# A change to a kernel

A Trainium2 kernel in raw Bass. Each change is traced through the code before it is run; then its result is given, and at the end why.

## The inputs

From the reference program:

~~~python
kernel_name = 'mk_adj_preln_d1_adj_1024_ce7db2'
_drawn_inputs = setup_inputs
def setup_inputs(seed: int = 0):
    np.random.seed(seed)
    _w = jnp.asarray
    def _rec_inputs():
        import jax
        import jax.numpy as jnp
        _gk = jax.random.key(seed)
        x = -0.0003929 + 0.9999 * jax.random.normal(jax.random.fold_in(_gk, 1), (32, 512, 1024), jnp.float32)
        _w = (1.0 + jnp.arange(512, dtype=jnp.float32)) ** -0.5
        _w = _w / _w.mean()
        _pij = jnp.clip(0.0078125 * _w[:, None] * _w[None, :], 0.0, 1.0)
        _a = jax.random.uniform(jax.random.fold_in(_gk, 2), (512, 512)) < _pij
        _a = jnp.logical_or(_a, jnp.swapaxes(_a, -1, -2))
        _a = jnp.logical_or(_a, jnp.eye(512, dtype=bool))
        _af = _a.astype(jnp.float32)
        _af = _af * jax.random.uniform(jax.random.fold_in(_gk, 3), (512, 512), jnp.float32, 0.05, 0.198159)
        adj = _af
        return x, adj
    x, adj = _rec_inputs()
    def _L0_gnn_setup():
        import jax, jax.numpy as jnp
        import numpy as np
        NEG_SLOPE = 0.01
        key = jax.random.key(seed)
        k1, k2, k3, k4, k5 = jax.random.split(key, 5)
        B, C, N, O = (32, 512, 1024, 512)
        x = jax.random.normal(k1, (B, C, N), dtype=jnp.float32)
        wq = jax.random.normal(k2, (C,), dtype=jnp.float32) * (1.0 / np.sqrt(C))
        wk = jax.random.normal(k3, (C,), dtype=jnp.float32) * (1.0 / np.sqrt(C))
        wm = jax.random.normal(k4, (O, C), dtype=jnp.float32) * (1.0 / np.sqrt(C))
        bm = jax.random.normal(k5, (O,), dtype=jnp.float32) * 0.01
        return {'x': x, 'wq': wq, 'wk': wk, 'wm': wm, 'bm': bm}
    _L0_gnn_all = _L0_gnn_setup()
    _L0_gnn_in = {k: v for k, v in _L0_gnn_all.items() if k in ('wq', 'wk', 'bm', )}
    del _L0_gnn_all
    return {
        "x": x,
        "adj": adj,
        "L0_gnn_wq": _L0_gnn_in["wq"],
        "L0_gnn_wk": _L0_gnn_in["wk"],
        "L0_gnn_bm": _L0_gnn_in["bm"],
    }
def setup_inputs(seed=0):
    import zlib
    import numpy as np
    out = dict(_drawn_inputs(seed))
    spreads = {}
    factors = {'L0_gnn_wq': 8.0, 'L0_gnn_wk': 8.0, 'L0_gnn_bm': 6.631}
    for name, (base, spread) in spreads.items():
        noise = np.random.default_rng([zlib.crc32(name.encode()), seed]).standard_normal(out[name].shape)
        drawn = base * np.exp(spread * noise) if base else spread * noise
        out[name] = jnp.asarray(drawn.astype(out[name].dtype))
    for name, factor in factors.items():
        out[name] = (out[name] * factor).astype(out[name].dtype)
    return out
~~~

## The kernel

This version passes the check below. Parts that the changes do not touch are left out, as marked.

~~~python
from contextlib import ExitStack
import concourse.bass as bass
from concourse import mybir
F32 = mybir.dt.float32
F16 = mybir.dt.float16
I32 = mybir.dt.int32
ALU = mybir.AluOpType
ACT = mybir.ActivationFunctionType
AX = mybir.AxisListType
P = 128
H_SCALE = 2.0 ** 10
P_SCALE = 2.0 ** 15
V_BITS = 2.0 ** 9
Q_BITS = 2.0 ** 12
EPS = 1e-5
LEAK = 0.01
NEWTON = 3
RATIO_CAP = 80.0
def gnn_layer(nc, x, adj, wq, wk, bm, out):
    B, C, N = x.shape
    O = adj.shape[0]
    CT, NT, OT = C // P, N // P, O // P
    HALF = N // 2
    U = 2 * OT
    G = 2 * NT
    RING = 3
    OH = O // 2
    QK = 2
    MIX = 4
    assert C == O == 512 and HALF == 512 and B % 2 == 0 and B >= 8
    PAIRS = B // 2 - 1
    with ExitStack() as ctx:
        def sb(name, shape, dt=F32):
            return ctx.enter_context(nc.sbuf_tensor(name, shape, dt))
        def bank(name):
            return ctx.enter_context(nc.psum_tensor(name, [P, 512], F32))
        def sem(name):
            return ctx.enter_context(nc.semaphore(name))
# ... lines 39 to 46 left out
        ab_row = sb("ab_row", [P, 2, N])
        den_row = sb("den_row", [P, 2, N])
# ... lines 49 to 54 left out
        ident = sb("ident", [P, P])
# ... lines 56 to 84 left out
        cols = sb("cols", [P, 2, 3, NT])
        den_part = sb("den_part", [P, 2, NT])
        den = sb("den", [P, NT])
        ab_pad = sb("ab_pad", [P, P])
        ab_col = ab_pad[:, 0:2 * NT].rearrange("p (r t) -> p r t", r=2)
        ab_t = sb("ab_t", [2 * NT, P])
        den_dram = nc.dram_tensor("den_rows", (2, P, NT), F32, kind="Internal").ap()
        ab_dram = nc.dram_tensor("ab_rows", (2, NT, P), F32, kind="Internal").ap()
        pair = [ctx.enter_context(nc.psum_tensor(f"pair{i}", [P, 2, 512], F32)) for i in range(2)]
        mix = [pair[i // 2][:, i % 2, :] for i in range(MIX)]
        ring = [bank(f"p_ring{i}") for i in range(RING)]
# ... lines 96 to 130 left out
        s_h32f = sem("first_h32_upper_channels")
        s_hlo = sem("h_split")
        s_qk = sem("first_qk_done")
        s_qf = sem("first_qk_copied")
        s_qc = sem("q_chain")
        s_qmT = sem("qmax_spread")
        s_exp = sem("exponentials")
        s_dw = sem("den_rows_written")
        s_dr = sem("den_rows_loaded")
        s_dn = sem("denominator_chain")
        s_aw = sem("ab_rows_written")
        s_ar = [sem(f"ab_rows_loaded_{i}") for i in range(2)]
        s_az = sem("ab_pad_zeroed")
        s_aT = sem("ab_transposed")
        s_at = sem("ab_rows_copied")
        s_lk = sem("leak_ready")
        s_p = sem("weight_ready")
        s_phi = sem("p_hi_ready")
        s_plo = sem("p_lo_ready")
        s_v = sem("v_psum_done")
        s_vhi = sem("v_hi_ready")
        s_vlo = [sem(f"v_split_{i}") for i in range(4)]
        s_acc = sem("unit_accumulated")
        s_y = [sem(f"relu_done_{i}") for i in range(2)]
        s_add = sem("unit_finished")
        s_st = [sem(f"stored_{k}") for k in range(U)]
        def nxt(b, by=1):
            j = b[1] + by
            return (b[0] + j // 2, j % 2)
        def at(b, batch):
            return isinstance(b[0], int) and b == batch
        def cnt(b, per, n):
            return b[0] * (2 * per) + (b[1] * per + n)
        def wait(eng, semaphore, value):
            if not (isinstance(value, int) and value <= 0):
                eng.wait_ge(semaphore, value)
        first, second = (0, 0), (0, 1)
        LN_OPS = 3 + 3 * NEWTON + 2 + 1
        Q_OPS = 7
        DEN_PARTS = 2
        DEN_LEN = N // DEN_PARTS
        D_OPS = NT * DEN_PARTS + 3
        block = ctx.enter_context(nc.Block())
        @block.sync
        def _(sp):
            def channels(b, c):
                return x[b[0] * 2 + b[1], c * P:(c + 1) * P, :]
            def load_x(b, c):
                wait(sp, s_h32, cnt(b, CT, c + 1 - CT))
                sp.dma_start(xs[:, c, :], channels(b, c)).then_inc(s_x[c], 16)
            def tile_of(tensor, b, k):
                hf, ot = divmod(k, OT)
                return tensor[b[0] * 2 + b[1], ot * P:(ot + 1) * P, hf * HALF:(hf + 1) * HALF]
            def load_residual(b, k):
                wait(sp, s_st[k], cnt(b, 16, 0))
                sp.dma_start(res[:, k, :], tile_of(x, b, k)).then_inc(s_xr[k], 16)
            def store(b, k):
                sp.wait_ge(s_add, cnt(b, U, k + 1))
                sp.dma_start(tile_of(out, b, k), res[:, k, :]).then_inc(s_st[k], 16)
            def write_den_rows(b):
                sp.wait_ge(s_exp, cnt(b, 2, 1))
                with nc.allow_non_contiguous_dma(reason="8 floats per partition and row"):
                    sp.dma_start(den_dram.rearrange("r p t -> p r t"), cols[:, b[1], 0:2, :]).then_inc(s_dw, 16)
            def load_den_rows(b):
                sp.wait_ge(s_dw, cnt(b, 16, 16))
                sp.dma_start(den_row[:, :, :].rearrange("p r n -> p (r n)"),
                             den_dram.rearrange("r p t -> (r p t)").partition_broadcast(P)).then_inc(s_dr, 16)
            def write_ab_rows(b):
                sp.wait_ge(s_at, cnt(b, 1, 1))
                sp.dma_start(ab_dram.rearrange("r t p -> (r t) p"), ab_t[:, :]).then_inc(s_aw, 16)
            def load_ab_rows(b):
                sp.wait_ge(s_aw, cnt(b, 16, 16))
                for hf in range(2):
                    nodes = slice(hf * HALF, (hf + 1) * HALF)
                    sp.dma_start(ab_row[:, :, nodes],
                                 ab_dram.rearrange("r t p -> r (t p)")[:, nodes].partition_broadcast(P)).then_inc(s_ar[hf], 16)
            for c in range(CT):
                sp.dma_start(xs[:, c, :], channels(first, c)).then_inc(s_x[c], 16)
            for ot in range(OT):
                sp.dma_start(wm_nat[:, ot, :], adj[ot * P:(ot + 1) * P, :]).then_inc(s_w[ot], 16)
            for c in range(CT):
                sp.dma_start(x_second[:, c, :], channels(second, c)).then_inc(s_x1[c], 16)
# ... lines 213 to 220 left out
            load_ab_rows(first)
            def period(b, one, two, three):
                if one:
                    write_den_rows(nxt(b))
                    load_den_rows(nxt(b))
                store(b, 0)
                for k in range(1, U):
                    if one and k == 4:
                        write_ab_rows(nxt(b))
                        load_ab_rows(nxt(b))
                    store(b, k)
                    if one:
                        load_residual(nxt(b), k - 1)
                    if three and k == 4:
                        for c in range(CT):
                            load_x(nxt(b, 3), c)
                if one:
                    load_residual(nxt(b), U - 1)
# ... lines 239 to 250 left out
        def _(pe):
            def transposed_weights():
                pe.wait_ge(s_id, 2)
                for ot in range(OT):
                    pe.wait_ge(s_wm[ot // 2], ot % 2 + 1)
                    for ct in range(CT):
                        mm = pe.transpose(wmT_ps[ct][:, ot * P:(ot + 1) * P],
                                          wm_nat[:, ot, ct * P:(ct + 1) * P], ident[:, :])
                        if ot == OT - 1:
                            mm.then_inc(s_wt, 1)
            def weight_columns():
                pe.wait_ge(s_id, 2)
                pe.wait_ge(s_wp, 1)
                pe.wait_ge(s_wv, 16 * 2)
                pe.transpose(wqkT_ps, wqk_pad[:, :], ident[:, :]).then_inc(s_wqT, 1)
            def weight_sums():
                pe.wait_ge(s_on, 1)
                pe.wait_ge(s_abs, 2)
                pe.matmul(sums_ps, ones[:, :], wqk_part[:, :], start=True, stop=True).then_inc(s_ws, 1)
            def first_qk(nt, lower):
                nodes = slice(nt * P, (nt + 1) * P)
                for ct in range(CT):
                    w_hi, w_lo = wmT_hi[:, ct, 0, OH:], wmT_lo[:, ct, 0, OH:]
                    if lower:
                        mm = pe.matmul(qk_lo_ps[:, nt, :], h_lo[:, 0, ct, nodes], w_hi, start=(ct == 0), stop=(ct == CT - 1))
                    else:
                        pe.matmul(qk_ps[:, nt, :], h_hi[:, 0, ct, nodes], w_hi, start=(ct == 0), stop=False)
                        mm = pe.matmul(qk_ps[:, nt, :], h_hi[:, 0, ct, nodes], w_lo, start=False, stop=(ct == CT - 1))
                return mm
            def first_pass(nt, ct, h, w, start=False, stop=False, done=False):
                for half in range(2):
                    mm = pe.matmul(pair[nt % 2][:, half, 0:OH], h[:, 0, ct, nt * P:(nt + 1) * P], w[:, ct, half, 0:OH],
                                   start=start, stop=stop)
                    if done:
                        mm.then_inc(s_v, 1)
            def first_tiles():
                for ct in range(CT):
# ... lines 288 to 291 left out
                for nt in range(NT):
                    mm = first_qk(nt, False)
                mm.then_inc(s_qk, 1)
                for ct in range(CT):
                    pe.wait_ge(s_wl, ct + 1)
                    first_pass(0, ct, h_hi, wmT_lo)
                for ct in range(CT):
                    first_pass(1, ct, h_hi, wmT_hi, start=(ct == 0))
                pe.wait_ge(s_hlo, CT)
                for nt in range(NT):
                    mm = first_qk(nt, True)
                mm.then_inc(s_qk, 1)
                for ct in range(CT):
                    first_pass(0, ct, h_lo, wmT_hi, stop=(ct == CT - 1), done=(ct == CT - 1))
# ... lines 306 to 308 left out
                for ct in range(CT):
                    first_pass(1, ct, h_lo, wmT_hi, stop=(ct == CT - 1), done=(ct == CT - 1))
            def second_pass(nt, ct, h, w, start=False, stop=False, done=False):
                for half, cols_of in enumerate((OH + QK, OH)):
                    mm = pe.matmul(pair[nt % 2][:, half, 0:cols_of], h[:, 1, ct, nt * P:(nt + 1) * P], w[:, ct, half, 0:cols_of],
                                   start=start, stop=stop)
                    if done:
                        mm.then_inc(s_v, 1)
            def second_tiles():
                for nt in range(2):
                    for half in range(2):
                        pe.wait_ge(s_vlo[2 * nt + half], NT // 2)
                    for ct in range(CT):
                        pe.wait_ge(s_hhi, CT + ct + 1)
                        second_pass(nt, ct, h_hi, wmT_hi, start=(ct == 0))
                        second_pass(nt, ct, h_hi, wmT_lo)
                for nt in range(2):
                    for ct in range(CT):
                        pe.wait_ge(s_hlo, CT + ct + 1)
                        second_pass(nt, ct, h_lo, wmT_hi, stop=(ct == CT - 1), done=(ct == CT - 1))
            def spread_qmax(b):
                pe.wait_ge(s_qc, cnt(b, Q_OPS, 3))
                pe.transpose(qmax_ps, qmax_p[:, 0:1].to_broadcast([P, P]), ident[:, :]).then_inc(s_qmT, 1)
            def transpose_ab(b):
                if at(b, first):
                    pe.wait_ge(s_az, 1)
                pe.wait_ge(s_dn, cnt(b, D_OPS, D_OPS))
                pe.transpose(ab_ps, ab_pad[:, :], ident[:, :]).then_inc(s_aT, 1)
            def v_tile(b, nt):
                if nt == 0:
                    pe.wait_ge(s_hlo, cnt(b, CT, CT))
                ps, nodes = pair[nt % 2], slice(nt * P, (nt + 1) * P)
                for half, cols_of in enumerate((OH + QK, OH)):
                    if nt < 2:
                        wait(pe, s_y[half], cnt(b, U // 2, nt + 3 - U))
                    else:
                        pe.wait_ge(s_vlo[2 * (nt % 2) + half], cnt(b, NT // 2, nt // 2))
                    for ct in range(CT):
                        hi, lo = h_hi[:, b[1], ct, nodes], h_lo[:, b[1], ct, nodes]
                        bank, w_hi, w_lo = ps[:, half, 0:cols_of], wmT_hi[:, ct, half, 0:cols_of], wmT_lo[:, ct, half, 0:cols_of]
                        pe.matmul(bank, hi, w_hi, start=(ct == 0), stop=False)
                        pe.matmul(bank, hi, w_lo, start=False, stop=False)
                        mm = pe.matmul(bank, lo, w_hi, start=False, stop=(ct == CT - 1))
                    mm.then_inc(s_v, 1)
            def unit(b, k, one, two):
                hf, ot = divmod(k, OT)
                if k >= MIX:
# ... lines 356 to 361 left out
                for nt in range(NT):
# ... lines 363 to 369 left out
                    if ot == 0:
                        pe.wait_ge(s_plo, cnt(b, G, NT * hf + nt + 1))
                    pe.matmul(ps[:, :], v_hi[:, b[1], nt, chans], p_hi[:, hf, nt, :], start=(nt == 0), stop=False)
                    pe.matmul(ps[:, :], v_hi[:, b[1], nt, chans], p_lo[:, hf, nt, :], start=False, stop=False)
                    mm = pe.matmul(ps[:, :], v_lo[:, b[1], nt, chans], p_hi[:, hf, nt, :],
                                   start=False, stop=(nt == NT - 1))
                mm.then_inc(s_acc, 1)
            def v_phase(b):
                for nt in range(NT):
                    v_tile(b, nt)
            def period(b, one, two):
                for k in range(U):
                    unit(b, k, one, two)
                if two:
                    v_phase(nxt(b, 2))
            weight_columns()
            weight_sums()
            transposed_weights()
            first_tiles()
            for nt in range(2, NT):
                v_tile(first, nt)
            second_tiles()
            for nt in range(2, NT):
                if nt == 3:
                    transpose_ab(first)
                v_tile(second, nt)
            period((0, 0), True, True)
            period((0, 1), True, True)
            with pe.Fori(1, PAIRS) as i:
                period((i, 0), True, True)
                period((i, 1), True, True)
            period((PAIRS, 0), True, False)
            period((PAIRS, 1), False, False)
        @block.scalar
        def _(act):
            def load_weights():
                act.wait_ge(s_wp, 1)
                for i, w in enumerate((wq, wk)):
                    act.dma_start(wqk_pad[i * CT:(i + 1) * CT, :], w.rearrange("(t p) -> t p", p=P)).then_inc(s_wv, 16)
            def load_bias():
                with nc.allow_non_contiguous_dma(reason="512 biases, once"):
                    act.dma_start(bias_o[:, :], bm.rearrange("(t p) -> p t", p=P)).then_inc(s_bl, 16)
            def absolute_sums():
                act.wait_ge(s_wqT, 1)
                act.activation(wqk_col[:, :, :], wqkT_ps[:, 0:2 * CT].rearrange("p (i t) -> p i t", i=2), ACT.Copy).then_inc(s_wcp, 1)
                for i in range(2):
                    act.activation(scrap_wqk[:, i, :], wqkT_ps[:, i * CT:(i + 1) * CT], ACT.Abs,
                                   accum_out=wqk_part[:, i:i + 1]).then_inc(s_abs, 1)
                for ot in range(OT):
                    act.wait_ge(s_w[ot], 16)
                    act.activation(scrap_wm[:, ot, :], wm_nat[:, ot, :], ACT.Abs,
                                   accum_out=rows[:, ot:ot + 1]).then_inc(s_abs, 1)
                load_bias()
            def weights_upper():
                for ct in range(CT):
                    act.wait_ge(s_wt, ct + 1)
                    act.activation(wmT_hi[:, ct, :, 0:OH], wmT_ps[ct].rearrange("p (h o) -> p h o", h=2), ACT.Copy).then_inc(s_wh, 1)
            def h_upper(b, ct):
                if ct == 0:
                    act.wait_ge(s_ln, cnt(b, LN_OPS, LN_OPS))
                    wait(act, s_v, cnt(b, 2 * NT, -2 * NT))
                src = x_second if at(b, second) else xs
                act.activation(h_hi[:, b[1], ct, :], src[:, ct, :], ACT.Relu, bias=ln_shift[:, b[1], ct:ct + 1],
                               scale=ln_scale[:, b[1], ct:ct + 1]).then_inc(s_hhi, 1)
            def h_full(b, ct):
                wait(act, s_hlo, cnt(b, CT, ct - 1))
                src = x_second if at(b, second) else xs
                act.activation(h32[:, ct % 2, :], src[:, ct, :], ACT.Relu, bias=ln_shift[:, b[1], ct:ct + 1],
                               scale=ln_scale[:, b[1], ct:ct + 1]).then_inc(s_h32, 1)
            def h_full_first(ct):
                act.activation(ab_row[:, ct - 2, :], xs[:, ct, :], ACT.Relu, bias=ln_shift[:, 0, ct:ct + 1],
                               scale=ln_scale[:, 0, ct:ct + 1]).then_inc(s_h32f, 1)
            def second_mean(i):
                act.wait_ge(s_x1[2 + i], 16)
                act.activation(p_scrap[:, 0, i, :], x_second[:, 2 + i, :], ACT.Copy, accum_out=sums[:, i, 0:1]).then_inc(s_mm, 1)
                act.wait_ge(s_mm, 2 * i + 1)
                act.activation(minus_mean[:, i:i + 1], sums[:, i, 0:1], ACT.Copy, scale=-1.0 / N).then_inc(s_mm, 1)
            def second_square(i):
                act.wait_ge(s_mm, 2 * i + 2)
                act.activation(p_scrap[:, 1, i, :], x_second[:, 2 + i, :], ACT.Square, bias=minus_mean[:, i:i + 1],
                               accum_out=sums[:, i, 1:2]).then_inc(s_mo, 1)
            def exponentials(b):
                act.wait_ge(s_qc, cnt(b, Q_OPS, Q_OPS))
                act.activation(cols[:, b[1], 0:2, :], logs[:, 0:2, :], ACT.Exp).then_inc(s_exp, 1)
                act.activation(cols[:, b[1], 2, :], logs[:, 2, :], ACT.Exp, scale=1.0 - LEAK).then_inc(s_exp, 1)
            def leak(b, t):
                hf, nt = divmod(t, NT)
                if nt == 0:
                    act.wait_ge(s_ar[hf], cnt(b, 16, 16))
                if t == 0:
                    act.wait_ge(s_exp, cnt(b, 2, 1))
                wait(act, s_plo, cnt(b, G, t - RING + 1 if t >= RING else 0))
                act.activation(ring[t % RING][:, :], ab_row[:, 1, hf * HALF:(hf + 1) * HALF], ACT.Copy,
                               scale=cols[:, b[1], 1, nt:nt + 1]).then_inc(s_lk, 1)
            def p_upper(b, t):
                hf, nt = divmod(t, NT)
                act.wait_ge(s_p, cnt(b, G, t + 1))
                if nt == 0:
                    wait(act, s_acc, cnt(b, U, OT * (hf + 1) - U))
                act.activation(p_hi[:, hf, nt, :], ring[t % RING][:, :], ACT.Copy, scale=P_SCALE).then_inc(s_phi, 1)
            def v_upper(b, nt):
                for half in range(2):
                    act.wait_ge(s_v, cnt(b, 2 * NT, 2 * nt + half + 1))
                    bank = pair[nt % 2][:, half, :]
                    if half == 0 and not at(b, first):
                        act.activation(qk4[:, nt, :], bank[:, OH:OH + QK], ACT.Copy)
                    act.activation(v_hi[:, b[1], nt, half * OH:(half + 1) * OH], bank[:, 0:OH], ACT.Copy,
                                   scale=1.0 / H_SCALE).then_inc(s_vhi, 1)
            def relu(b, k):
                hf, ot = divmod(k, OT)
                if k == 0 and at(b, first):
                    act.wait_ge(s_un, 2)
                    act.wait_ge(s_bl, 16)
                act.wait_ge(s_acc, cnt(b, U, k + 1))
                wait(act, s_add, cnt(b, U, k - 1))
                act.activation(y[:, k % 2, :], mix[k % MIX][:, :], ACT.Relu, bias=bias_o[:, ot:ot + 1],
                               scale=unscale_o[:, ot:ot + 1]).then_inc(s_y[k % 2], 1)
            def period(b, one, two):
                h = nxt(b, 2)
                leak(b, NT)
                leak(b, NT + 1)
                for nt in range(NT):
                    p_upper(b, NT + nt)
                    if nt < NT - 2:
                        leak(b, NT + nt + 2)
                    if one and nt == 1:
                        exponentials(nxt(b))
                    if nt == 5:
                        relu(b, 0)
                if two:
                    h_upper(h, 0)
                    h_full(h, 0)
                relu(b, 1)
                if two:
                    h_upper(h, 1)
                    h_full(h, 1)
                relu(b, 2)
                if two:
                    h_upper(h, 2)
                    h_upper(h, 3)
                relu(b, 3)
                if two:
                    h_full(h, 2)
                    h_full(h, 3)
                relu(b, 4)
                if one:
                    n = nxt(b)
                    if at(b, first):
                        relu(b, 5)
                        relu(b, 6)
                    leak(n, 0)
                    leak(n, 1)
                    if at(b, first):
                        relu(b, 7)
                    for nt in range(NT):
                        p_upper(n, nt)
                        if nt < NT - 2:
                            leak(n, nt + 2)
                        if nt == 0 and not at(b, first):
                            relu(b, 5)
                        if nt == (1 if two else 3) and not at(b, first):
                            relu(b, 6)
                        if nt == (3 if two else 5) and not at(b, first):
                            relu(b, 7)
                        if two and nt in ((2, 4) if at(b, first) else (4, 6)):
                            v_upper(h, (nt - 2) // 2 if at(b, first) else nt // 2 - 2)
                else:
                    relu(b, 5)
                    relu(b, 6)
                    relu(b, 7)
                if two:
                    for nt in range(2, NT):
                        v_upper(h, nt)
            load_weights()
            absolute_sums()
            for ct in range(CT):
                h_upper(first, ct)
            weights_upper()
            h_full_first(2)
            h_full_first(3)
            second_mean(0)
            second_square(0)
            second_mean(1)
            v_upper(first, 0)
            second_square(1)
            exponentials(first)
            v_upper(first, 1)
            v_upper(first, 2)
            v_upper(first, 3)
            h_upper(second, 0)
            v_upper(first, 4)
            h_full(second, 0)
            h_upper(second, 1)
            v_upper(first, 5)
            h_full(second, 1)
            v_upper(first, 6)
            h_upper(second, 2)
            v_upper(first, 7)
            h_upper(second, 3)
            h_full(second, 2)
            h_full(second, 3)
            for nt in range(5):
                v_upper(second, nt)
            act.wait_ge(s_mo, 2)
            leak(first, 0)
            leak(first, 1)
            for nt in range(NT):
                p_upper(first, nt)
                if nt in (0, 2, 4):
                    v_upper(second, 5 + nt // 2)
                if nt < NT - 2:
                    leak(first, nt + 2)
            period((0, 0), True, True)
            period((0, 1), True, True)
            with act.Fori(1, PAIRS) as i:
                period((i, 0), True, True)
                period((i, 1), True, True)
            period((PAIRS, 0), True, False)
            period((PAIRS, 1), False, False)
        @block.vector
        def _(dve):
            def weight_sums_bounded():
                dve.wait_ge(s_abs, OT + 2)
                dve.wait_ge(s_ws, 1)
                dve.tensor_scalar(rows[:, 0:OT], rows[:, 0:OT], 1e-25, 1e30, ALU.max, ALU.min).then_inc(s_su, 1)
                dve.tensor_scalar(rows[:, OT:], sums_ps, 1e-25, 1e30, ALU.max, ALU.min).then_inc(s_su, 1)
            def weight_powers():
                dve.wait_ge(s_su, 2)
                dve.tensor_scalar(pow2[:, :].bitcast(I32), rows[:, :].bitcast(I32), 0x7F800000, None,
                                  ALU.bitwise_and).then_inc(s_su, 1)
            def weight_inverses():
                dve.wait_ge(s_su, 3)
                dve.reciprocal(inv2[:, :], pow2[:, :]).then_inc(s_su, 1)
            def weights_lower(ct):
                dve.wait_ge(s_wh, ct + 1)
                dve.tensor_tensor(wmT_lo[:, ct, :, 0:OH], wmT_ps[ct].rearrange("p (h o) -> p h o", h=2),
                                  wmT_hi[:, ct, :, 0:OH], ALU.subtract).then_inc(s_wl, 1)
            def statistics(b, ct):
                if at(b, second):
                    src = x_second
                    dve.wait_ge(s_x1[ct], 16)
                else:
                    src = xs
                    dve.wait_ge(s_x[ct], 16 if at(b, first) else cnt(b, 16, 0))
                for s in range(2):
                    ins = dve.bn_stats(stats[:, ct, s, :], src[:, ct, s * HALF:(s + 1) * HALF])
                if ct == (1 if at(b, second) else CT - 1):
                    ins.then_inc(s_ln, 1)
            def normaliser_step(b, n):
                dve.wait_ge(s_ln, cnt(b, LN_OPS, n + 1))
                newton, part = divmod(n - 3, 3)
                if n == 0:
                    dve.memset(half_y2[:, :], 0.0)
                    if at(b, second):
                        dve.wait_ge(s_mo, 2)
                        dve.tensor_scalar(moments[:, 2:, :], sums[:, :, :], 1.0 / N, None, ALU.mult)
                    for ct in range(2 if at(b, second) else CT):
                        ins = dve.bn_aggr(moments[:, ct, :], stats[:, ct, :, :].rearrange("p s j -> p (s j)"))
                elif n == 1:
                    ins = dve.tensor_scalar(var_eps[:, :], moments[:, :, 1], EPS, None, ALU.add)
                elif n == 2:
                    ins = dve.tensor_scalar(rstd[:, :].bitcast(I32), var_eps[:, :].bitcast(I32), -0.5, float(0x5F3759DF),
                                            ALU.mult, ALU.add)
                elif newton < NEWTON and part == 0:
                    ins = dve.scalar_tensor_tensor(out=half_y2[:, :], in0=rstd[:, :], scalar=-0.5, in1=rstd[:, :],
                                                   op0=ALU.mult, op1=ALU.mult)
                elif newton < NEWTON and part == 1:
                    ins = dve.tensor_tensor(t_y[:, :], half_y2[:, :], var_eps[:, :], ALU.mult)
                elif newton < NEWTON:
                    ins = dve.scalar_tensor_tensor(out=rstd[:, :], in0=t_y[:, :], scalar=1.5, in1=rstd[:, :],
                                                   op0=ALU.add, op1=ALU.mult)
                elif part == 0:
                    ins = dve.tensor_scalar(ln_scale[:, b[1], :], rstd[:, :], H_SCALE, None, ALU.mult)
                else:
                    ins = dve.scalar_tensor_tensor(out=ln_shift[:, b[1], :], in0=moments[:, :, 0], scalar=-H_SCALE,
                                                   in1=rstd[:, :], op0=ALU.mult, op1=ALU.mult)
                ins.then_inc(s_ln, 1)
            def normaliser(b, steps=range(LN_OPS - 1)):
                for n in steps:
                    normaliser_step(b, n)
            def h_full_first(ct):
                dve.wait_ge(s_ln, LN_OPS)
                dve.tensor_scalar(h32[:, ct, :], xs[:, ct, :], ln_scale[:, 0, ct:ct + 1],
                                  ln_shift[:, 0, ct:ct + 1], ALU.mult, ALU.add).then_inc(s_h32, 2)
            def h_lower_first(ct):
                dve.wait_ge(s_hhi, ct + 1)
                if ct < 2:
                    src = h32[:, ct, :]
                    dve.wait_ge(s_h32, 2 * (ct + 1))
                else:
                    src = ab_row[:, ct - 2, :]
                    dve.wait_ge(s_h32f, ct - 1)
                dve.scalar_tensor_tensor(out=h_lo[:, 0, ct, :], in0=src, scalar=0.0,
                                         in1=h_hi[:, 0, ct, :], op0=ALU.max, op1=ALU.subtract).then_inc(s_hlo, 1)
            def copy_ab(b):
                dve.wait_ge(s_aT, cnt(b, 1, 1))
                dve.tensor_copy(ab_t[:, :], ab_ps[0:2 * NT, :]).then_inc(s_at, 1)
            def h_lower(b, ct):
                dve.wait_ge(s_hhi, cnt(b, CT, ct + 1))
                dve.wait_ge(s_h32, cnt(b, CT, ct + 1))
                dve.tensor_tensor(h_lo[:, b[1], ct, :], h32[:, ct % 2, :], h_hi[:, b[1], ct, :],
                                  ALU.subtract).then_inc(s_hlo, 1)
            def q_link(b, n, ins):
                ins.then_inc(s_qc, 1)
                dve.wait_ge(s_qc, cnt(b, Q_OPS, n))
            def q_head(b):
                if at(b, first):
                    dve.wait_ge(s_qk, 2)
                    dve.tensor_copy(qk4[:, :, :], qk_ps).then_inc(s_qf, 1)
                    dve.wait_ge(s_qf, 1)
                    dve.tensor_tensor(qk4[:, :, :], qk4[:, :, :], qk_lo_ps, ALU.add).then_inc(s_qf, 1)
                    dve.wait_ge(s_qf, 2)
                    dve.wait_ge(s_un, 1)
                else:
                    dve.wait_ge(s_vhi, cnt(b, 2 * NT, 2 * NT))
                q_link(b, 1, dve.tensor_scalar(qk[:, 0, :], qk4[:, :, 0], unscale_q[:, 0:1], None, ALU.mult))
                dve.tensor_scalar(qk[:, 1, :], qk4[:, :, 1], unscale_q[:, 1:2], None, ALU.mult).then_inc(s_qc, 1)
                dve.tensor_reduce(qmax_p[:, :], qk[:, 0, :], AX.X, ALU.max).then_inc(s_qc, 1)
            def q_tail(b):
                dve.wait_ge(s_qmT, cnt(b, 1, 1))
                q_link(b, 4, dve.tensor_reduce(qmax[:, :], qmax_ps, AX.X, ALU.max))
                dve.tensor_scalar(logs[:, 0, :], qk[:, 0, :], qmax[:, 0:1], None, ALU.subtract).then_inc(s_qc, 1)
                dve.tensor_scalar(logs[:, 1, :], qk[:, 0, :], qmax[:, 0:1], LEAK, ALU.subtract,
                                  ALU.mult).then_inc(s_qc, 1)
                dve.tensor_scalar(logs[:, 2, :], qk[:, 1, :], qmax[:, 0:1], RATIO_CAP, ALU.add,
                                  ALU.min).then_inc(s_qc, 1)
            def denominator(b, nt):
                if nt == 0:
                    dve.wait_ge(s_exp, cnt(b, 2, 2))
                    dve.wait_ge(s_dr, cnt(b, 16, 16))
                for part in range(DEN_PARTS):
                    done = nt * DEN_PARTS + part
                    nodes = slice(part * DEN_LEN, (part + 1) * DEN_LEN)
                    if done >= DEN_PARTS:
                        dve.wait_ge(s_dn, cnt(b, D_OPS, done + 1 - DEN_PARTS))
                    dve.scalar_tensor_tensor(out=den_out[:, nodes], in0=den_row[:, 0, nodes],
                                             scalar=cols[:, b[1], 2, nt:nt + 1], in1=den_row[:, 1, nodes],
                                             op0=ALU.mult, op1=ALU.max,
                                             accum_out=den_part[:, part, nt:nt + 1]).then_inc(s_dn, 1)
            def row_scales(b):
                dve.wait_ge(s_dn, cnt(b, D_OPS, NT * DEN_PARTS))
                dve.tensor_tensor(den[:, :], den_part[:, 0, :], den_part[:, 1, :], ALU.add).then_inc(s_dn, 1)
                dve.wait_ge(s_dn, cnt(b, D_OPS, D_OPS - 2))
                dve.reciprocal(ab_col[:, 1, :], den[:, :]).then_inc(s_dn, 1)
                dve.wait_ge(s_dn, cnt(b, D_OPS, D_OPS - 1))
                dve.tensor_tensor(ab_col[:, 0, :], cols[:, b[1], 2, :], ab_col[:, 1, :], ALU.mult).then_inc(s_dn, 1)
            def weight(b, t):
                hf, nt = divmod(t, NT)
                if nt == 0:
                    dve.wait_ge(s_ar[hf], cnt(b, 16, 16))
                if t == 0:
                    dve.wait_ge(s_exp, cnt(b, 2, 1))
                dve.wait_ge(s_lk, cnt(b, G, t + 1))
                dve.scalar_tensor_tensor(out=ring[t % RING][:, :], in0=ab_row[:, 0, hf * HALF:(hf + 1) * HALF],
                                         scalar=cols[:, b[1], 0, nt:nt + 1], in1=ring[t % RING][:, :],
                                         op0=ALU.mult, op1=ALU.max).then_inc(s_p, 1)
            def p_lower(b, t):
                hf, nt = divmod(t, NT)
                dve.wait_ge(s_phi, cnt(b, G, t + 1))
                dve.scalar_tensor_tensor(out=p_lo[:, hf, nt, :], in0=ring[t % RING][:, :], scalar=P_SCALE,
                                         in1=p_hi[:, hf, nt, :], op0=ALU.mult, op1=ALU.subtract).then_inc(s_plo, 1)
            def v_lower(b, nt, *halves):
                for half in halves or range(2):
                    chans = slice(half * OH, (half + 1) * OH)
                    dve.wait_ge(s_vhi, cnt(b, 2 * NT, 2 * nt + half + 1))
                    dve.scalar_tensor_tensor(out=v_lo[:, b[1], nt, chans], in0=pair[nt % 2][:, half, 0:OH],
                                             scalar=1.0 / H_SCALE, in1=v_hi[:, b[1], nt, chans], op0=ALU.mult,
                                             op1=ALU.subtract).then_inc(s_vlo[2 * (nt % 2) + half], 1)
            def half_0(b, two):
                v_after = (2, 4) if at(b, second) else (4, 6)
                weight(b, 0)
                for nt in range(NT):
                    if nt < NT - 1:
                        weight(b, nt + 1)
                    p_lower(b, nt)
                    if two and nt in v_after:
                        v_lower(nxt(b), v_after.index(nt))
            def early(b, one, two):
                h = nxt(b, 2)
                if one and not at(b, first):
                    q_head(nxt(b))
                weight(b, NT)
                for nt in range(NT):
                    if nt < NT - 1:
                        weight(b, NT + nt + 1)
                    p_lower(b, NT + nt)
                    if one and nt == 0:
                        q_tail(nxt(b))
                if one:
                    for nt in range(NT):
                        denominator(nxt(b), nt)
                    row_scales(nxt(b))
                if two:
                    h_lower(h, 0)
                    h_lower(h, 1)
                if one:
                    copy_ab(nxt(b))
                if two:
                    h_lower(h, 2)
                    h_lower(h, 3)
            def late(b, one, two, three):
                h = nxt(b, 2)
                if one:
                    half_0(nxt(b), two)
                if two:
                    if three:
                        statistics(nxt(b, 3), 0)
                    for nt in range(2, NT):
                        v_lower(h, nt)
                        if three and 2 <= nt < 1 + CT:
                            statistics(nxt(b, 3), nt - 1)
                        if three and nt == 5:
                            normaliser(nxt(b, 3))
            for ct in range(CT):
                statistics(first, ct)
            normaliser(first, range(0, 10))
            weight_sums_bounded()
            normaliser_step(first, 10)
            weight_powers()
            normaliser_step(first, 11)
            weight_inverses()
            normaliser(first, range(12, LN_OPS - 1))
            dve.wait_ge(s_su, 4)
            for ot in range(2):
                dve.tensor_scalar(wm_nat[:, ot, :], wm_nat[:, ot, :], inv2[:, ot:ot + 1], V_BITS,
                                  ALU.mult, ALU.mult).then_inc(s_wm[0], 1)
            h_full_first(0)
            h_full_first(1)
# ... lines 798 to 817 left out
            v_lower(first, 3)
            denominator(first, 0)
            v_lower(first, 4)
            denominator(first, 1)
            h_lower(second, 0)
            v_lower(first, 5)
            denominator(first, 2)
            h_lower(second, 1)
            v_lower(first, 6)
            denominator(first, 3)
            v_lower(first, 7)
            h_lower(second, 2)
            h_lower(second, 3)
            denominator(first, 4)
            denominator(first, 5)
            v_lower(second, 0)
            denominator(first, 6)
            v_lower(second, 1)
            denominator(first, 7)
            row_scales(first)
            statistics((1, 0), 0)
            copy_ab(first)
            v_lower(second, 2)
            statistics((1, 0), 1)
            statistics((1, 0), 2)
            v_lower(second, 3)
            statistics((1, 0), 3)
            v_lower(second, 4)
            weight(first, 0)
            for nt in range(NT):
                if nt < NT - 1:
                    weight(first, nt + 1)
                p_lower(first, nt)
                if nt in (0, 2, 4):
                    v_lower(second, 5 + nt // 2)
                if nt == 4:
                    q_head(second)
            normaliser((1, 0))
            early((0, 0), True, True)
            late((0, 0), True, True, True)
            early((0, 1), True, True)
            late((0, 1), True, True, True)
            early((1, 0), True, True)
            with dve.Fori(1, PAIRS - 1) as i:
                late((i, 0), True, True, True)
                early((i, 1), True, True)
                late((i, 1), True, True, True)
# ... lines 865 to 874 left out
            dve.wait_ge(s_y[(U - 1) % 2], cnt(last, U // 2, U // 2))
            dve.tensor_tensor(res[:, U - 1, :], res[:, U - 1, :], y[:, (U - 1) % 2, :], ALU.add).then_inc(s_add, 1)
        @block.gpsimd
        def _(pool):
            pool.memset(wqk_pad[:, :], 0.0).then_inc(s_wp, 1)
            pool.memset(ident[:, :], 1.0).then_inc(s_id, 1)
            pool.wait_ge(s_id, 1)
            pool.affine_select(out=ident[:, :], in_=ident[:, :], compare_op=ALU.is_equal, fill=0.0, base=0,
                               pattern=[[-1, P]], channel_multiplier=1).then_inc(s_id, 1)
            pool.memset(ones[:, :], 1.0).then_inc(s_on, 1)
            pool.memset(ab_pad[:, :], 0.0).then_inc(s_az, 1)
            pool.wait_ge(s_su, 4)
            for ot in range(2, OT):
                pool.tensor_scalar(wm_nat[:, ot, :], wm_nat[:, ot, :], inv2[:, ot:ot + 1], V_BITS,
                                   ALU.mult, ALU.mult).then_inc(s_wm[1], 1)
            pool.wait_ge(s_wcp, 1)
            for i in range(2):
                pool.tensor_scalar(wqk_col[:, i, :], wqk_col[:, i, :], inv2[:, OT + i:OT + i + 1], Q_BITS,
                                   ALU.mult, ALU.mult).then_inc(s_wc, 1)
            pool.wait_ge(s_wc, 2)
            hi = wmT_hi[:, :, 0, OH:].rearrange("p t i -> p i t")
            lo = wmT_lo[:, :, 0, OH:].rearrange("p t i -> p i t")
            pool.tensor_copy(hi, wqk_col[:, :, :]).then_inc(s_wqk, 1)
            pool.wait_ge(s_wqk, 1)
            pool.tensor_tensor(lo, wqk_col[:, :, :], hi, ALU.subtract).then_inc(s_wqk, 1)
            pool.tensor_scalar(unscale_q[:, :], pow2[:, OT:OT + 2], 1.0 / (Q_BITS * H_SCALE), None,
                               ALU.mult).then_inc(s_un, 1)
            pool.tensor_scalar(unscale_o[:, :], pow2[:, 0:OT], 1.0 / (V_BITS * P_SCALE), None,
                               ALU.mult).then_inc(s_un, 1)
            def finish(b, k):
                pool.wait_ge(s_xr[k], cnt(b, 16, 16))
                pool.wait_ge(s_y[k % 2], cnt(b, U // 2, k // 2 + 1))
                pool.tensor_tensor(res[:, k, :], res[:, k, :], y[:, k % 2, :], ALU.add).then_inc(s_add, 1)
            def period(b, units=U):
                for k in range(units):
                    finish(b, k)
            period((0, 0))
            period((0, 1))
            with pool.Fori(1, PAIRS) as i:
                period((i, 0))
                period((i, 1))
            period((PAIRS, 0))
            period((PAIRS, 1), U - 1)
_INS = ["x", "adj", "L0_gnn_wq", "L0_gnn_wk", "L0_gnn_bm"]
def kernel(**inputs):
# ... lines 920 to 925 left out
    for name in _INS:
        a = _np.ascontiguousarray(inputs[name])
        arrays[f"in_{name}_dram"] = a
        args.append(nc.dram_tensor(f"in_{name}_dram", a.shape, _mybir.dt.from_np(a.dtype), kind="ExternalInput").ap())
    shape = tuple(inputs["x"].shape)
    args.append(nc.dram_tensor("out_0_dram", shape, _mybir.dt.from_np(_np.dtype("float32")), kind="ExternalOutput").ap())
# ... lines 932 to 935 left out
~~~

## The check

Each version is built for the chip and then run in the instruction-level simulator with its race detector on. The run must end, and the outputs must be finite and agree with the reference within bounds. A version can fail by a data race, a semaphore race, a deadlock, NaN or inf, wrong values, a read of memory that it has not written, or a refusal by the build. The simulator fills memory that was never written with NaN and refuses most reads of bytes that still belong to an earlier tile.

## Change 1, to the kernel above

~~~diff
--- before.py
+++ after.py
@@ -138,11 +138,14 @@
         s_dw = sem("den_rows_written")
         s_dr = sem("den_rows_loaded")
         s_dn = sem("denominator_chain")
+        s_pd = sem("gpsimd_denominators")
         s_aw = sem("ab_rows_written")
         s_ar = [sem(f"ab_rows_loaded_{i}") for i in range(2)]
         s_az = sem("ab_pad_zeroed")
         s_aT = sem("ab_transposed")
         s_at = sem("ab_rows_copied")
+        s_rT = sem("first_rows_spread")
+        s_rw = sem("first_rows_in_place")
         s_lk = sem("leak_ready")
         s_p = sem("weight_ready")
         s_phi = sem("p_hi_ready")
@@ -168,6 +171,7 @@
         LN_OPS = 3 + 3 * NEWTON + 2 + 1
         Q_OPS = 7
         DEN_PARTS = 2
+        POOL_DENS = 2
         DEN_LEN = N // DEN_PARTS
         D_OPS = NT * DEN_PARTS + 3
         block = ctx.enter_context(nc.Block())
@@ -200,7 +204,7 @@
                 sp.dma_start(ab_dram.rearrange("r t p -> (r t) p"), ab_t[:, :]).then_inc(s_aw, 16)
             def load_ab_rows(b):
                 sp.wait_ge(s_aw, cnt(b, 16, 16))
-                for hf in range(2):
+                for hf in range(1 if at(b, first) else 0, 2):
                     nodes = slice(hf * HALF, (hf + 1) * HALF)
                     sp.dma_start(ab_row[:, :, nodes],
                                  ab_dram.rearrange("r t p -> r (t p)")[:, nodes].partition_broadcast(P)).then_inc(s_ar[hf], 16)
@@ -334,6 +338,12 @@
                     pe.wait_ge(s_az, 1)
                 pe.wait_ge(s_dn, cnt(b, D_OPS, D_OPS))
                 pe.transpose(ab_ps, ab_pad[:, :], ident[:, :]).then_inc(s_aT, 1)
+            def spread_rows():
+                pe.wait_ge(s_dn, D_OPS)
+                for r in range(2):
+                    for nt in range(NT // 2):
+                        mm = pe.transpose(ring[r][:, nt * P:(nt + 1) * P], ab_col[:, r, nt:nt + 1].to_broadcast([P, P]), ident[:, :])
+                    mm.then_inc(s_rT, 1)
             def v_tile(b, nt):
                 if nt == 0:
                     pe.wait_ge(s_hlo, cnt(b, CT, CT))
@@ -390,7 +400,8 @@
                 v_tile(first, nt)
             second_tiles()
             for nt in range(2, NT):
-                if nt == 3:
+                if nt == 4:
+                    spread_rows()
                     transpose_ab(first)
                 v_tile(second, nt)
             period((0, 0), True, True)
@@ -452,10 +463,16 @@
                 act.wait_ge(s_qc, cnt(b, Q_OPS, Q_OPS))
                 act.activation(cols[:, b[1], 0:2, :], logs[:, 0:2, :], ACT.Exp).then_inc(s_exp, 1)
                 act.activation(cols[:, b[1], 2, :], logs[:, 2, :], ACT.Exp, scale=1.0 - LEAK).then_inc(s_exp, 1)
+            def leak_rows_from_bank():
+                act.wait_ge(s_rT, 2)
+                act.wait_ge(s_hlo, CT)
+                act.activation(ab_row[:, 1, 0:HALF], ring[1][:, :], ACT.Copy).then_inc(s_rw, 1)
             def leak(b, t):
                 hf, nt = divmod(t, NT)
-                if nt == 0:
-                    act.wait_ge(s_ar[hf], cnt(b, 16, 16))
+                if t == 0 and at(b, first):
+                    act.wait_ge(s_rw, 2)
+                elif nt == 0:
+                    act.wait_ge(s_ar[hf], cnt(b, 16, 16 * hf))
                 if t == 0:
                     act.wait_ge(s_exp, cnt(b, 2, 1))
                 wait(act, s_plo, cnt(b, G, t - RING + 1 if t >= RING else 0))
@@ -568,15 +585,16 @@
             h_upper(second, 3)
             h_full(second, 2)
             h_full(second, 3)
-            for nt in range(5):
+            for nt in range(3):
                 v_upper(second, nt)
+            leak_rows_from_bank()
             act.wait_ge(s_mo, 2)
             leak(first, 0)
             leak(first, 1)
             for nt in range(NT):
                 p_upper(first, nt)
-                if nt in (0, 2, 4):
-                    v_upper(second, 5 + nt // 2)
+                if nt in (0, 2, 3, 5, 7):
+                    v_upper(second, {0: 3, 2: 4, 3: 5, 5: 6, 7: 7}[nt])
                 if nt < NT - 2:
                     leak(first, nt + 2)
             period((0, 0), True, True)
@@ -707,16 +725,25 @@
                                              op0=ALU.mult, op1=ALU.max,
                                              accum_out=den_part[:, part, nt:nt + 1]).then_inc(s_dn, 1)
             def row_scales(b):
-                dve.wait_ge(s_dn, cnt(b, D_OPS, NT * DEN_PARTS))
-                dve.tensor_tensor(den[:, :], den_part[:, 0, :], den_part[:, 1, :], ALU.add).then_inc(s_dn, 1)
+                there = POOL_DENS * DEN_PARTS if at(b, first) else 0
+                if there:
+                    dve.wait_ge(s_pd, there)
+                dve.wait_ge(s_dn, cnt(b, D_OPS, NT * DEN_PARTS - there))
+                dve.tensor_tensor(den[:, :], den_part[:, 0, :], den_part[:, 1, :], ALU.add).then_inc(s_dn, 1 + there)
                 dve.wait_ge(s_dn, cnt(b, D_OPS, D_OPS - 2))
                 dve.reciprocal(ab_col[:, 1, :], den[:, :]).then_inc(s_dn, 1)
                 dve.wait_ge(s_dn, cnt(b, D_OPS, D_OPS - 1))
                 dve.tensor_tensor(ab_col[:, 0, :], cols[:, b[1], 2, :], ab_col[:, 1, :], ALU.mult).then_inc(s_dn, 1)
+            def scale_rows_from_bank():
+                dve.wait_ge(s_rT, 1)
+                dve.wait_ge(s_hlo, CT)
+                dve.tensor_copy(ab_row[:, 0, 0:HALF], ring[0][:, :]).then_inc(s_rw, 1)
             def weight(b, t):
                 hf, nt = divmod(t, NT)
-                if nt == 0:
-                    dve.wait_ge(s_ar[hf], cnt(b, 16, 16))
+                if t == 0 and at(b, first):
+                    dve.wait_ge(s_rw, 2)
+                elif nt == 0:
+                    dve.wait_ge(s_ar[hf], cnt(b, 16, 16 * hf))
                 if t == 0:
                     dve.wait_ge(s_exp, cnt(b, 2, 1))
                 dve.wait_ge(s_lk, cnt(b, G, t + 1))
@@ -831,27 +858,22 @@
             denominator(first, 4)
             denominator(first, 5)
             v_lower(second, 0)
-            denominator(first, 6)
             v_lower(second, 1)
-            denominator(first, 7)
             row_scales(first)
             statistics((1, 0), 0)
+            v_lower(second, 2)
+            scale_rows_from_bank()
             copy_ab(first)
-            v_lower(second, 2)
-            statistics((1, 0), 1)
-            statistics((1, 0), 2)
-            v_lower(second, 3)
-            statistics((1, 0), 3)
-            v_lower(second, 4)
             weight(first, 0)
             for nt in range(NT):
                 if nt < NT - 1:
                     weight(first, nt + 1)
                 p_lower(first, nt)
-                if nt in (0, 2, 4):
-                    v_lower(second, 5 + nt // 2)
-                if nt == 4:
-                    q_head(second)
+                if nt in (0, 2, 3, 5, 7):
+                    v_lower(second, {0: 3, 2: 4, 3: 5, 5: 6, 7: 7}[nt])
+            for ct in range(1, CT):
+                statistics((1, 0), ct)
+            q_head(second)
             normaliser((1, 0))
             early((0, 0), True, True)
             late((0, 0), True, True, True)
@@ -901,6 +923,21 @@
                                ALU.mult).then_inc(s_un, 1)
             pool.tensor_scalar(unscale_o[:, :], pow2[:, 0:OT], 1.0 / (V_BITS * P_SCALE), None,
                                ALU.mult).then_inc(s_un, 1)
+            def denominator(nt):
+                if nt == NT - POOL_DENS:
+                    pool.wait_ge(s_exp, 2)
+                    pool.wait_ge(s_dr, 16)
+                for part in range(DEN_PARTS):
+                    nodes = slice(part * DEN_LEN, (part + 1) * DEN_LEN)
+                    done = (nt - NT + POOL_DENS) * DEN_PARTS + part
+                    if done >= DEN_PARTS:
+                        pool.wait_ge(s_pd, done + 1 - DEN_PARTS)
+                    pool.scalar_tensor_tensor(out=y[:, part, :], in0=den_row[:, 0, nodes],
+                                              scalar=cols[:, 0, 2, nt:nt + 1], in1=den_row[:, 1, nodes],
+                                              op0=ALU.mult, op1=ALU.max,
+                                              accum_out=den_part[:, part, nt:nt + 1]).then_inc(s_pd, 1)
+            for nt in range(NT - POOL_DENS, NT):
+                denominator(nt)
             def finish(b, k):
                 pool.wait_ge(s_xr[k], cnt(b, 16, 16))
                 pool.wait_ge(s_y[k % 2], cnt(b, U // 2, k // 2 + 1))
~~~

### Trace

1. Hunks in order.
 - New semaphores `s_pd`, `s_rT`, `s_rw`; constant `POOL_DENS = 2`.
 - `load_ab_rows(first)` sends only hf=1, so `s_ar[0]` loses one increment of 16.
 - PE `spread_rows` writes `ring[0]` and `ring[1]`; it and `transpose_ab(first)` now precede `v_tile(second, 4)`.
 - ACT `leak_rows_from_bank` copies `ring[1]` to `ab_row[:, 1, 0:HALF]`. `leak` gets new waits, and `v_upper(second, 3)` and `v_upper(second, 4)` move into the loop.
 - DVE `row_scales` waits on `s_pd` and increments `s_dn` by 5. `scale_rows_from_bank` copies `ring[0]` to `ab_row[:, 0, 0:HALF]`. `weight` gets new waits; denominators 6 and 7 are removed; `v_lower`, statistics and `q_head(second)` are reordered.
 - Pool takes denominators 6 and 7, with `y` as scratch and `den_part` as accumulator output.

2. `s_dn` count for the first batch. D_OPS = 8*2+3 = 19. DVE runs nt 0..5, giving 12 increments. `row_scales` has there = 4 and waits for 16-4 = 12. The add increments by 1+4, giving 17, which is D_OPS-2. The reciprocal gives 18 and the product 19. The second batch starts from 19, as `cnt(b, D_OPS, ...)` expects. Increments above 1 on DVE already appear as `then_inc(s_h32, 2)`. The counts agree.

3. Pool denominators. nt=6: done = 0, 1 without a chain wait; nt=7: done = 2 waits `s_pd` >= 1, done = 3 waits >= 2. So the rewrite of `y[:, 0, :]` follows its first write, and likewise for `y[:, 1, :]`. The slice of 512 floats matches DEN_LEN = 512. Inputs: `den_row` through `s_dr` 16, `cols` through `s_exp` 2. All operands are in SBUF, as the Trainium skill's GPSIMD page demands of an engine without PSUM access. Whether the builder takes `scalar_tensor_tensor` with `accum_out` on this engine is not stated there; this remains an open, modest risk.

4. Could `y` or `den_part` race? `den_part` columns 6 and 7 are read by DVE after `s_pd` >= 4. Could `den_out`, whose declaration is left out, share bytes with `y`? In `early`, denominators of the next batch run while ACT's relus write `y` with nothing between them, so such sharing would already have raced. The first relu write of `y` needs `s_acc` from unit 0; PE reaches that after `spread_rows`, which waits for `s_dn` 19, itself behind `s_pd` 4. That orders Pool before ACT. The next `den_row` load needs exponentials of the second batch, behind `q_tail(second)`, which follows `row_scales(first)` on DVE. The Pool read is therefore over.

5. Transposes. `ab_col[:, r, nt:nt+1].to_broadcast([P, P])` has value a[k] in row k; its transpose has a[n] in column n on every partition. Four blocks of 128 fill columns 0..511, exactly one 2 KiB bank. The order is (t p), as in `ab_dram.rearrange("r t p -> r (t p)")`. r=0 goes to row 0, which `weight` reads, and r=1 to row 1, which `leak` reads. `spread_qmax` already uses the same form in fp32. By the skill's PSUM page, transposes packed into a bank are fine because nothing accumulates.

6. Does something still own `ring[0]` or `ring[1]` when PE writes? The aliases of the small PSUM tiles are left out. Printed readers: `weights_lower`, the `qk_ps` and `qk_lo_ps` reads in `q_head(first)`, and the bounded sums are DVE operations whose results lead to the denominators. ACT's reads of `wmT_ps` and `wqkT_ps` are behind `s_wh` and `s_abs`, on which DVE waited. `s_dn` 19 covers them all. `ab_ps` and `qmax_ps` are written in steady state while leaks rotate through the ring, so placing them there would already have collided.

7. Readers and later writers of the ring. DVE reads `ring[0]` after `s_rT` 1 while PE may write `ring[1]`: different banks. ACT reads `ring[1]` after `s_rT` 2. PE's matmuls complete in program order, so an increment on the fourth transpose covers the bank. `leak(first, 0)` overwrites `ring[0]` after `s_rw` >= 2. Only two increments of `s_rw` exist, one from each copy, so 2 means both are complete. `leak(first, 1)` follows on ACT. This closes the bank reuse.

8. `ab_row` bytes. `h_full_first` put channel data there for DVE's `h_lower_first`. Both copies wait `s_hlo` >= 4, reached only when the four first-batch operations are done. The hf=1 DMA writes columns 512..1023, disjoint from the copies. `weight` waits `s_rw` 2 before reading row 0, and `leak` waits the same before reading row 1, so ACT's own write-then-read is also behind a semaphore.

9. `s_ar[0]` counts. For (0,1): `cnt(b, 16, 0)` = 16, met by its first hf=0 load. For (1,0): 32, met by the second load. In the loop: 32i and 32i+16. hf=1 still uses 16, 32, 48. The first batch at t=8 waits `s_ar[1]` 16. The second batch's load of hf=0 sits behind `copy_ab(second)`, after the first batch's half-0 weights and leaks. No count is off by one.

10. Deadlock before the loop. `v_tile(second, 2)` needs `v_lower(second, 0)`, and tile 3 needs `v_lower(second, 1)`; both precede `row_scales`. PE then waits for `s_dn`, which needs Pool only. ACT does `v_upper(second, 0..2)`, then waits `s_rT`. DVE's `v_lower(second, 2)` needs only tile 2, already issued ahead of `spread_rows`. `scale_rows_from_bank`, `copy_ab` and tile 4 then proceed. No cycle appears.

11. The loop. nt=0: ACT `p_upper(0)`, `v_upper(second, 3)`, `leak(2)`; DVE `weight(1)`, `p_lower(0)`, `v_lower(second, 3)`. Tile 5 then starts; ACT's `v_upper(second, 5)` at nt=3 has it. At nt=2, `v_upper(second, 4)` needs tile 4, freed by `v_lower(second, 2)`. At nt=5, tile 6 needs `v_lower(second, 4)` from DVE's nt=2; at nt=7, tile 7 needs `v_lower(second, 5)` from nt=3. `leak(nt+2)` waits `s_plo` >= nt, satisfied by DVE's previous iteration. All five pieces 3..7 occur once on each engine.

12. Moved work. `q_head(second)` waits `s_vhi` 32, complete after ACT's loop. Statistics 1..3 still precede `normaliser((1, 0))`. PE's `unit` is partly left out; could its early units have leaned on `v_lower(second, 7)` coming before some `p_lower`? Unit 0 could start after `p_lower(first, 0)`, which even earlier preceded `v_lower(second, 6)` on `pair[0]`, so a separate bank wait had to exist. Its counts are unchanged.

13. Forecast. No data race, semaphore miscount or cycle was found in the printed lines. The riskiest new access is PE's write into `ring[0]`/`ring[1]` with the copies and leaks after it; `pe.wait_ge(s_dn, D_OPS)` closes the front and `s_rw` 2 the back. The main residual risk is a refusal of the accumulator form on Pool, then hidden aliases. A pass is expected.

Verdict before the run: it passes the check (chance of passing: 77 in 100).

### Result

The version was refused by the build.

~~~text
ValueError: I-6670: Engine Pool is invalid for TensorScalarPtr instruction. Must be DVE. A scalar_tensor_tensor runs only on the Vector engine (DVE), and the compiler refuses the program. Use nc.vector.scalar_tensor_tensor
  line 969, in kernel: gnn_layer(nc, *args)
  line 899, in gnn_layer: @block.gpsimd
  line 940, in _: denominator(nt)
  line 935, in denominator: pool.scalar_tensor_tensor(out=y[:, part, :], in0=den_row[:, 0, nodes],
~~~

## Trying a fix

The message says that `scalar_tensor_tensor` runs only on DVE. The Pool block's new `denominator(nt)` issues it at line 935, reached from line 940 on the first call, nt = 6; step 3 had left this form as an open risk, and step 13 named it as the main one. A repair can keep denominators 6 and 7 on Pool using instructions it accepts: `tensor_scalar` with a column scalar, which the same block already uses on `wm_nat`, then `tensor_tensor` max, then a sum. Halving adds (widths 256 down to 1) give that sum without an accumulator output or an unproven reduction. Each denominator takes 2 + 9 = 11 chained steps covering both parts, so `row_scales` must wait for `s_pd` 22, while its `s_dn` arithmetic keeps 4. This is the only printed Pool use of that instruction.

~~~diff
--- before.py
+++ after.py
@@ -173,4 +173,5 @@
         DEN_PARTS = 2
         POOL_DENS = 2
+        POOL_STEPS = 11
         DEN_LEN = N // DEN_PARTS
         D_OPS = NT * DEN_PARTS + 3
@@ -728,5 +729,5 @@
                 there = POOL_DENS * DEN_PARTS if at(b, first) else 0
                 if there:
-                    dve.wait_ge(s_pd, there)
+                    dve.wait_ge(s_pd, POOL_DENS * POOL_STEPS)
                 dve.wait_ge(s_dn, cnt(b, D_OPS, NT * DEN_PARTS - there))
                 dve.tensor_tensor(den[:, :], den_part[:, 0, :], den_part[:, 1, :], ALU.add).then_inc(s_dn, 1 + there)
@@ -928,13 +929,17 @@
                     pool.wait_ge(s_exp, 2)
                     pool.wait_ge(s_dr, 16)
-                for part in range(DEN_PARTS):
-                    nodes = slice(part * DEN_LEN, (part + 1) * DEN_LEN)
-                    done = (nt - NT + POOL_DENS) * DEN_PARTS + part
-                    if done >= DEN_PARTS:
-                        pool.wait_ge(s_pd, done + 1 - DEN_PARTS)
-                    pool.scalar_tensor_tensor(out=y[:, part, :], in0=den_row[:, 0, nodes],
-                                              scalar=cols[:, 0, 2, nt:nt + 1], in1=den_row[:, 1, nodes],
-                                              op0=ALU.mult, op1=ALU.max,
-                                              accum_out=den_part[:, part, nt:nt + 1]).then_inc(s_pd, 1)
+                done = (nt - NT + POOL_DENS) * POOL_STEPS
+                parts = [den_row[:, r, :].rearrange("p (h n) -> p h n", h=DEN_PARTS) for r in range(2)]
+                if done:
+                    pool.wait_ge(s_pd, done)
+                pool.tensor_scalar(y[:, :, :], parts[0], cols[:, 0, 2, nt:nt + 1], 1.0,
+                                   ALU.mult, ALU.mult).then_inc(s_pd, 1)
+                pool.wait_ge(s_pd, done + 1)
+                pool.tensor_tensor(y[:, :, :], y[:, :, :], parts[1], ALU.max).then_inc(s_pd, 1)
+                for n in range(2, POOL_STEPS):
+                    width = DEN_LEN >> (n - 1)
+                    target = den_part[:, :, nt:nt + 1] if width == 1 else y[:, :, 0:width]
+                    pool.wait_ge(s_pd, done + n)
+                    pool.tensor_tensor(target, y[:, :, 0:width], y[:, :, width:2 * width], ALU.add).then_inc(s_pd, 1)
             for nt in range(NT - POOL_DENS, NT):
                 denominator(nt)
~~~

Every Pool instruction now has a form like one already in the block, apart from max as the operation. The steps are chained through `s_pd`, so each read of `y` follows its write; the total of 22 is what `row_scales` waits for before it reads `den_part`. The sums are the same up to fp32 rounding. Remaining risks are the left-out shape or sharing of `y`, likely two rows of 512 floats, and a ring or ordering fault hidden so far by the refusal. Chance of passing: 80 in 100.

The patched version was refused by the build.

~~~text
AssertionError: tensor_tensor on nc.gpsimd: max with in0 dt.float32, in1 dt.float32 and out dt.float32 has no Pool-engine datapath: with a floating-point out the Pool engine runs only pow, or add, subtract and mult on floating-point inputs (neuron-cc: NCC_IBIR766 "the Pool engine only supports pow/add/subtract/mult for float TensorTensor", or NCC_IXCG966 / NCC_IXCG083 when in0 is a 32- or 64-bit integer); use nc.vector.tensor_tensor
  line 974, in kernel: gnn_layer(nc, *args)
  line 900, in gnn_layer: @block.gpsimd
  line 945, in _: denominator(nt)
  line 938, in denominator: pool.tensor_tensor(y[:, :, :], y[:, :, :], parts[1], ALU.max).then_inc(s_pd, 1)
~~~

### A second try, on top of the first

The first fault is gone: the `tensor_scalar` product built, and a second fault now shows, which the first patch brought in. The message says that a float `tensor_tensor` on Pool runs only pow, add, subtract and mult, and line 938 asks for `ALU.max` on `y` and `parts[1]`. The step needs a maximum built from accepted operations. max(a, b) equals relu(a - b) + b, so Pool can subtract and add while ACT, which already runs `ACT.Relu`, clears the negatives in `y`. Each denominator then takes 13 steps: product, subtraction, relu, addition and nine halving adds, 26 in all for `row_scales`. ACT can serve both after `v_upper(second, 2)`, ahead of `leak_rows_from_bank`, whose `s_rT` wait depends on `row_scales`. The other Pool `tensor_tensor` calls use only add or subtract.

~~~diff
--- before.py
+++ after.py
@@ -173,5 +173,5 @@
         DEN_PARTS = 2
         POOL_DENS = 2
-        POOL_STEPS = 11
+        POOL_STEPS = 13
         DEN_LEN = N // DEN_PARTS
         D_OPS = NT * DEN_PARTS + 3
@@ -465,4 +465,7 @@
                 act.activation(cols[:, b[1], 0:2, :], logs[:, 0:2, :], ACT.Exp).then_inc(s_exp, 1)
                 act.activation(cols[:, b[1], 2, :], logs[:, 2, :], ACT.Exp, scale=1.0 - LEAK).then_inc(s_exp, 1)
+            def pool_relu(i):
+                act.wait_ge(s_pd, i * POOL_STEPS + 2)
+                act.activation(y[:, :, :], y[:, :, :], ACT.Relu).then_inc(s_pd, 1)
             def leak_rows_from_bank():
                 act.wait_ge(s_rT, 2)
@@ -589,4 +592,6 @@
             for nt in range(3):
                 v_upper(second, nt)
+            for i in range(POOL_DENS):
+                pool_relu(i)
             leak_rows_from_bank()
             act.wait_ge(s_mo, 2)
@@ -936,7 +941,9 @@
                                    ALU.mult, ALU.mult).then_inc(s_pd, 1)
                 pool.wait_ge(s_pd, done + 1)
-                pool.tensor_tensor(y[:, :, :], y[:, :, :], parts[1], ALU.max).then_inc(s_pd, 1)
-                for n in range(2, POOL_STEPS):
-                    width = DEN_LEN >> (n - 1)
+                pool.tensor_tensor(y[:, :, :], y[:, :, :], parts[1], ALU.subtract).then_inc(s_pd, 1)
+                pool.wait_ge(s_pd, done + 3)
+                pool.tensor_tensor(y[:, :, :], y[:, :, :], parts[1], ALU.add).then_inc(s_pd, 1)
+                for n in range(4, POOL_STEPS):
+                    width = DEN_LEN >> (n - 3)
                     target = den_part[:, :, nt:nt + 1] if width == 1 else y[:, :, 0:width]
                     pool.wait_ge(s_pd, done + n)
~~~

Pool now issues only mult, subtract and add on floats, and ACT's relu has an existing form. Every step waits for the count of the one before, across both engines, up to 26. ACT reaches its relus once tile 2 of the second batch is done, which needs only `v_lower(second, 0)`, ahead of `row_scales`, so no cycle forms. The extra rounding is of fp32 size. Left-out aliases of `y` or the ring banks remain the main risk. Chance of passing: 82 in 100.

The patched version passed the check.

The run confirms that the patched version builds, ends without a reported race and agrees with the reference; it was not run on a chip. The patch cures the fault and keeps denominators 6 and 7 off DVE. It gives up Pool's independence: ACT must run two relus and wait on `s_pd` before `leak_rows_from_bank`. "needs only `v_lower(second, 0)`" is false: `second_tiles`, ahead of tile 2 on PE, also waits for first-batch `v_lower` pieces and for `s_hlo`; those DVE calls also precede `row_scales`. The first try called max on Pool accepted, which its run refuted. The use of `y` as two rows of 512 floats was a guess at a left-out line, borne out by the pass.

## Why change 1 failed

The build's rule decides the case: `scalar_tensor_tensor` exists on DVE alone, whatever the memories, semaphores or accumulator output. Before the change every printed call of it was a `dve.` call. The first try then met a second rule, which its message gives: with a floating-point output, Pool's `tensor_tensor` has pow, or add, subtract and mult on floating-point inputs, and no max. Pool's printed `tensor_tensor` calls before the change, one for `lo` and one in `finish`, use subtract and add, which kept them legal.

On a chip. The build refuses this version, so no program exists and nothing reaches a chip.

The trace in hindsight. Step 3 is where the forecast failed. It quoted the right call, checked the memory (SBUF, no PSUM) and the widths, then wrote "this remains an open, modest risk". Legality of the instruction on Pool was the first thing to settle, because the call is issued on every build. It also tied the doubt to `accum_out`; the message refuses `scalar_tensor_tensor` itself, so step 13's "accumulator form" is too narrow.

The printed code held a hint, though no proof: every existing `scalar_tensor_tensor` is a `dve.` call, while Pool's elementwise work is `memset`, `affine_select`, `tensor_scalar`, `tensor_copy` and `tensor_tensor`. The new line is the first of its kind there. The same hint applied to the operation: no printed Pool `tensor_tensor` before the tries used max, and the first try's forecast noted that exception without settling it.

The arithmetic of steps 2 and 9 recounts correctly. The tries left the `s_rw` and `s_ar` scheme and the `s_dn` counts alone, and the patched version passes, which supports the conclusions of steps 2 and 5 to 9 in the simulator. One reason in step 6 is wrong: the `wmT_lo` columns that `weights_lower` writes do not lead to the denominators; PE's own waits on `s_wl` in `first_tiles` put those reads before `spread_rows`. The chain that steps 3, 4 and 10 describe for Pool never ran in that form; the patched version has 13 steps for each denominator, one of them on ACT, so Pool is no longer all that PE's wait for `s_dn` needs beyond DVE.

To carry over. When a change moves work to another engine, check first that this engine accepts that very instruction with that very operation and dtype; a `scalar_tensor_tensor` moved from DVE to Pool is refused whatever its operands and waits, and so is a float `tensor_tensor` with max.
